# A change to a kernel

A Trainium2 kernel in raw Bass. Each change is traced through the code before it is run; then its result is given, and at the end why.

## The inputs

The reference program's inputs, by name, type and shape:

~~~text
x: float32 [2, 1024, 256]
ctx_512: float32 [2, 64, 128]
g_xattn: float32 [2]
g_ffn: float32 [2]
L0_xattn_ln1_g: float32 [256]
L0_xattn_ln1_b: float32 [256]
L0_xattn_ln2_g: float32 [256]
L0_xattn_ln2_b: float32 [256]
L0_xattn_a1_wq: float32 [16, 256, 32]
L0_xattn_a1_wk: float32 [16, 256, 32]
L0_xattn_a1_wv: float32 [16, 256, 32]
L0_xattn_a1_li1_w: float32 [512, 256]
L0_xattn_a1_li1_b: float32 [256]
L0_xattn_a1_lnx_g: float32 [256]
L0_xattn_a1_lnx_b: float32 [256]
L0_xattn_a1_lny_g: float32 [256]
L0_xattn_a1_lny_b: float32 [256]
L0_xattn_a1_ln3_g: float32 [256]
L0_xattn_a1_ln3_b: float32 [256]
L0_xattn_a1_li2_w: float32 [256, 1024]
L0_xattn_a1_li2_b: float32 [1024]
L0_xattn_a1_li3_w: float32 [1024, 256]
L0_xattn_a1_li3_b: float32 [256]
L0_xattn_a2_wq: float32 [16, 256, 32]
L0_xattn_a2_wk: float32 [16, 128, 32]
L0_xattn_a2_wv: float32 [16, 128, 32]
L0_xattn_a2_li1_w: float32 [512, 256]
L0_xattn_a2_li1_b: float32 [256]
L0_xattn_a2_lnx_g: float32 [256]
L0_xattn_a2_lnx_b: float32 [256]
L0_xattn_a2_lny_g: float32 [128]
L0_xattn_a2_lny_b: float32 [128]
L0_xattn_a2_ln3_g: float32 [256]
L0_xattn_a2_ln3_b: float32 [256]
L0_xattn_a2_li2_w: float32 [256, 1024]
L0_xattn_a2_li2_b: float32 [1024]
L0_xattn_a2_li3_w: float32 [1024, 256]
L0_xattn_a2_li3_b: float32 [256]
L0_ffn_wqkv: float32 [2, 256, 1536]
L0_ffn_q_scale: float32 [2, 64]
L0_ffn_k_scale: float32 [2, 64]
L0_ffn_wo: float32 [2, 512, 256]
L0_ffn_ln_g: float32 [2, 256]
L0_ffn_ln_b: float32 [2, 256]
L0_ffn_w1: float32 [2, 256, 1364]
L0_ffn_b1: float32 [2, 1364]
L0_ffn_w2: float32 [2, 682, 256]
L0_ffn_b2: float32 [2, 256]
L1_xattn_Wq: float32 [256, 256]
L1_xattn_bq: float32 [256]
L1_xattn_Wk: float32 [128, 256]
L1_xattn_bk: float32 [256]
L1_xattn_Wv: float32 [128, 256]
L1_xattn_bv: float32 [256]
L1_xattn_Wo: float32 [256, 256]
L1_xattn_bo: float32 [256]
L1_ffn_norm_weight: float32 [256]
L1_ffn_router_weight: float32 [16, 256]
L1_ffn_router_bias: float32 [16]
L1_ffn_fc1_weight: float32 [16, 1024, 256]
L1_ffn_fc1_bias: float32 [16, 1024]
L1_ffn_fc2_weight: float32 [16, 256, 1024]
L1_ffn_fc2_bias: float32 [16, 256]
~~~

## The kernel

This version passes the check below. Parts that the changes do not touch are left out, as marked.

~~~python
def build(nc, io, out):
    import concourse.bass as bass
    from concourse import mybir
    from collections import namedtuple
    from contextlib import ExitStack
    F32, F16, BF16, U32, I32 = mybir.dt.float32, mybir.dt.float16, mybir.dt.bfloat16, mybir.dt.uint32, mybir.dt.int32
    ALU = mybir.AluOpType
    ACT = mybir.ActivationFunctionType
    X = mybir.AxisListType.X
    P = 128
    B, N, D = io["x"].shape
    TOK = B * N
    NT = TOK // P
    TPB = N // P
    J = 4
    G = NT // J
    GW = J * P
# ... lines 18 to 30 left out
    def sb(name, shape, dt=F32, where=None):
        return (where or stack).enter_context(nc.sbuf_tensor(name, shape, dt))
    def ps(name, shape, where, dt=F32):
        return where.enter_context(nc.psum_tensor(name, shape, dt))
# ... lines 35 to 38 left out
    with stack:
        xres = sb("xres", [P, NT, D])
        x0res = sb("x0res", [P, NT, D])
        ident = sb("ident", [P, P])
# ... lines 43 to 46 left out
        HD = H1 * D1
        MC = HD // P
# ... lines 49 to 57 left out
        def tail_weights(phase, name, c, width=P):
# ... lines 59 to 85 left out
        CT, CD = io["ctx_512"].shape[1:]
# ... lines 87 to 132 left out
        with ExitStack() as c:
# ... lines 134 to 159 left out
            with nc.Block() as block:
# ... lines 161 to 297 left out
                def _(act):
# ... lines 299 to 308 left out
                    def affine(g):
# ... lines 310 to 312 left out
                        for k in range(KD):
                            act.activation(xTs[g % 2][:, k, :], zps[k][:], ACT.Identity, bias=aff[:, 1, k:k + 1],
                                           scale=aff[:, 0, k:k + 1]).then_inc(s.affine_done, 1)
                        for k in range(KD):
                            act.activation(yTs[g % 2][:, k, :], zps[k][:], ACT.Identity, bias=aff[:, 3, k:k + 1],
                                           scale=aff[:, 2, k:k + 1]).then_inc(s.affine_done, 1)
                    def high_part(g, n):
# ... lines 320 to 323 left out
                        act.activation(parts[:, t, 0, m, :], pps[n % 6][:], ACT.Copy,
                                       scale=SCALE1 if t == 0 else 1.0).then_inc(s.hi_done, 1)
# ... lines 326 to 390 left out
        with ExitStack() as c:
            QUAD = 4
            QUADS = B * H1 // QUAD
            UNITS = QUADS * TPB * QUAD
            prob = sb("prob", [P, 3, N], F32, c)
            probT = sb("probT", [P, 6, N], F32, c)
            after = sb("after", [P, P], F32, c)
            negmax = sb("negmax", [P, 4], F32, c)
            rowsum = sb("rowsum", [P, 2, QUAD], F32, c)
            rinv = sb("rinv", [P, 2, QUAD], F32, c)
# ... lines 401 to 403 left out
            def place(n):
# ... lines 405 to 407 left out
            def evac_parts(n):
                j, total = place(n)[2], blocks(n)
                if total <= 4:
                    return [("act" if j % 2 else "dve", 0, total)]
                low, high = ("dve", "act") if total == TPB else ("act", "dve")
# ... lines 413 to 420 left out
            with nc.Block() as block:
# ... lines 422 to 430 left out
                def _(pe):
                    def score(n):
                        quad, i, j = place(n)
                        buf = quad % 2 * QUAD + j
# ... lines 435 to 448 left out
                    def turn(n):
                        i, total = place(n)[1], blocks(n)
# ... lines 451 to 455 left out
                    def weigh(tile):
                        last = tile * QUAD + QUAD - 1
                        quad, i, _ = place(last)
                        total = blocks(last)
                        acc = slots[home(tile)]
                        for who, sem in (("act", s.evac_act), ("dve", s.evac_dve)):
                            if evacuated(who, last):
                                pe.wait_ge(sem, evacuated(who, last))
                        for at in range(total):
                            t = i + 1 + at if at < total - 1 else i
                            if t == i:
                                pe.wait_ge(s.masked, last + 1)
                            for j in range(QUAD):
                                mm = pe.matmul(acc[j * D1:(j + 1) * D1, 512:512 + P], vres[:, quad * QUAD + j, t, :],
                                               probT[:, (tile * QUAD + j) % 6, at * P:(at + 1) * P],
                                               start=(at == 0), stop=(at == total - 1))
                        mm.then_inc(s.pv_done, 1)
                        pe.wait_ge(s.widened, tile + 1)
                        pe.transpose(acc[:, 512 + P:512 + 2 * P], rwide[:, tile % 2, :, :].rearrange("p h d -> p (h d)"),
                                     ident[:]).then_inc(s.r_turned, 1)
# ... lines 476 to 485 left out
                def _(dve):
# ... lines 487 to 491 left out
                    def evacuate(n):
                        for who, lo, hi in evac_parts(n):
                            if who == "dve":
                                dve.wait_ge(s.turned, n + 1)
                                if n >= 6:
                                    dve.wait_ge(s.pv_done, (n - 6) // QUAD + 1)
                                dve.tensor_copy(probT[:, n % 6, lo * P:hi * P], slots[n % 4][:, lo * P:hi * P]).then_inc(s.evac_dve, 1)
# ... lines 499 to 521 left out
                def _(act):
# ... lines 523 to 531 left out
                    def evacuate(n):
                        for who, lo, hi in evac_parts(n):
                            if who == "act":
                                act.wait_ge(s.turned, n + 1)
                                if n >= 6:
                                    act.wait_ge(s.pv_done, (n - 6) // QUAD + 1)
                                act.copy(probT[:, n % 6, lo * P:hi * P], slots[n % 4][:, lo * P:hi * P]).then_inc(s.evac_act, 1)
# ... lines 539 to 552 left out
                def _(pool):
# ... lines 554 to 558 left out
                    for n in range(UNITS):
                        tile, total = n // QUAD, blocks(n)
# ... lines 561 to 574 left out
        def attention_tail(phase, weights, out_T, finish):
# ... lines 576 to 578 left out
            with ExitStack() as c:
# ... lines 580 to 593 left out
                tps = [ps(f"{phase}tps{i}", [P, GW], c) for i in range(4)]
# ... lines 595 to 598 left out
                with nc.Block() as block:
                    @block.gpsimd
                    def _(pool):
# ... lines 602 to 613 left out
                        def sums(g):
# ... lines 615 to 617 left out
                            for j in range(J):
                                pool.tensor_tensor(x1c[:, j, :], x1[:, j, :], x0res[:, g * J + j, :], ALU.add).then_inc(s.sum1, 1)
                            for j in range(J):
                                pool.wait_ge(s.sum1, g * J + j + 1)
                                pool.tensor_tensor(x1c[:, j, :], x1c[:, j, :], b3[:], ALU.add).then_inc(s.sum2, 1)
                        def inverse2(g, q):
                            two = slice(2 * q, 2 * q + 2)
                            pool.wait_ge(s.moments2, g * J + 2 * q + 2)
                            pool.tensor_scalar(var[:, 1, two], mom2[:, two, 1], EPS, None, ALU.add).then_inc(s.var2, 1)
# ... lines 627 to 644 left out
                    def _(dve):
                        def hidden_input(g):
# ... lines 647 to 650 left out
                            for q in range(2):
                                dve.wait_ge(s.p1_done, g * J + 2 * q + 2)
                                dve.tensor_tensor(x1[:, 2 * q:2 * q + 2, :], p1[q][:], xb[:, 2 * q:2 * q + 2, :],
                                                  ALU.add).then_inc(s.x1_done, 1)
# ... lines 655 to 666 left out
                        def result(g):
# ... lines 668 to 670 left out
                            for q in range(2):
                                two = range(2 * q, 2 * q + 2)
                                dve.wait_ge(s.p3_done, g * J + 2 * q + 2)
                                dve.tensor_tensor(y[:, 2 * q:2 * q + 2, :], p3[q][:], x1c[:, 2 * q:2 * q + 2, :],
                                                  ALU.add).then_inc(s.y_done, 1)
                                dve.wait_ge(s.y_done, g * 2 + q + 1)
                                if finish == "gate":
                                    for j in two:
                                        t = g * J + j
                                        dve.scalar_tensor_tensor(out=xres[:, t, :], in0=y[:, j, :], scalar=gate[:, 0:1],
                                                                 in1=xres[:, t, :], op0=ALU.mult, op1=ALU.add).then_inc(s.gated, 1)
# ... lines 682 to 696 left out
                                for j in two:
                                    t = g * J + j
                                    if finish == "norm":
                                        dve.wait_ge(s.scaled, g * J + j + 1)
                                        dve.scalar_tensor_tensor(out=x0res[:, t, :], in0=y[:, j, :], scalar=rs2[:, j:j + 1], in1=nb[:],
                                                                 op0=ALU.mult, op1=ALU.add).then_inc(s.x_out, 1)
# ... lines 703 to 712 left out
                    def _(act):
                        for g in range(G):
                            if g > 0:
                                act.wait_ge(s.h_done, g * FC)
                            for k in range(KD):
                                act.wait_ge(s.z_turned, g * KD + k + 1)
                                act.activation(zT[:, k, :], tps[k][:], ACT.Identity, bias=aff[:, 1, k:k + 1],
                                               scale=aff[:, 0, k:k + 1]).then_inc(s.zT_done, 1)
# ... lines 721 to 727 left out
                    def _(pe):
# ... lines 729 to 736 left out
                        def turn_z(g):
# ... lines 738 to 740 left out
                            for k in range(KD):
                                for j in range(J):
                                    mm = pe.transpose(tps[k][:, j * P:(j + 1) * P], z[:, j, k * P:(k + 1) * P], ident[:])
                                mm.then_inc(s.z_turned, 1)
                        def hidden(g):
                            pe.wait_ge(s.zT_done, g * KD + KD)
                            for f in range(FC):
                                if g * FC + f >= 2:
                                    pe.wait_ge(s.gelu_done, g * FC + f - 1)
                                for k in range(KD):
                                    mm = pe.matmul(tps[2 + f % 2][:], w2[:, k, f * P:(f + 1) * P], zT[:, k, :],
# ... lines 752 to 774 left out
        attention_tail("t1", t1_weights, lambda t, m: ores[:, t // TPB * MC + m, t % TPB * P:(t % TPB + 1) * P], "norm")
        t1ctx.close()
        def cross_attention(phase, H, DK, src, res, weights, affine, biases, scale, ahead):
            W = H * DK
            MC = W // P
            HQ = P // DK
            NW = HQ * CT
            NP2 = H // 2
            WIDE = 2 * DK
            NC = P // WIDE
            LEAD_X, LEAD_Q, LEAD_S = 10, 6, 2
            y, wq, wk, wv, aff, yaff, bq, bk, bv = weights
            with ExitStack() as c:
                yst = sb(phase + "yst", [P, 6], F32, c)
                ymo = sb(phase + "ymo", [P, 2], F32, c)
                yvar = sb(phase + "yvar", [P, 1], F32, c)
                yrs = sb(phase + "yrs", [P, 1], F32, c)
                yn = sb(phase + "yn", [P, CD], F32, c)
                yT = sb(phase + "yT", [P, P], F32, c)
# ... lines 794 to 800 stand in the diff
                vblk = sb(phase + "vblk", [P, B, NP2, 2, DK], F32, c)
                AHEAD = 4
                xst = sb(phase + "xst", [P, AHEAD, 6], F32, c)
                xmo = sb(phase + "xmo", [P, AHEAD, 2], F32, c)
                xvar = sb(phase + "xvar", [P, AHEAD], F32, c)
                xrs = sb(phase + "xrs", [P, AHEAD], F32, c)
                z = sb(phase + "z", [P, 2, D], F32, c)
# ... lines 808 to 825 stand in the diff
                    return n // J * MC + n % J
                def asked(n):
                    return live(n) and n % J < MC
                START = -LEAD_X - AHEAD
                with nc.Block() as block:
                    @block.sync
                    def _(sp):
                        sp.wait_ge(s.next_in, ahead(sp, s.next_in))
                    @block.gpsimd
                    def _(pool):
                        pool.memset(hmask[:], 1.0).then_inc(s.filled, 1)
                        pool.memset(vmask[:], 1.0).then_inc(s.filled, 1)
                        pool.wait_ge(s.filled, 2)
                        def inverse_deviation(t):
                            pool.wait_ge(s.x_moments, t + 1)
                            r = t % AHEAD
                            pool.tensor_scalar(xvar[:, r:r + 1], xmo[:, r, 1:2], EPS, None, ALU.add).then_inc(s.x_var, 1)
                            pool.wait_ge(s.x_var, t + 1)
                            if t >= AHEAD:
                                pool.wait_ge(s.z_done, t - AHEAD + 1)
                            pool.tensor_tensor(xrs[:, r:r + 1], xvar[:, r:r + 1], power[:, 0:1], ALU.pow).then_inc(s.x_rstd, 1)
                        inverse_deviation(0)
                        if affine:
                            pool.wait_ge(s.y_moments, 1)
                            pool.tensor_scalar(yvar[:], ymo[:, 1:2], EPS, None, ALU.add).then_inc(s.y_var, 1)
                            pool.wait_ge(s.y_var, 1)
                            pool.tensor_tensor(yrs[:], yvar[:], power[:, 0:1], ALU.pow).then_inc(s.y_rstd, 1)
                        for t in range(1, 4):
                            inverse_deviation(t)
                        for mask, width, n in ((hmask, DK, HQ), (vmask, CT, 2)):
                            pool.affine_select(out=mask[:], in_=mask[:], compare_op=ALU.is_ge, fill=0.0, base=0,
                                               pattern=[[-width, n]], channel_multiplier=1).then_inc(s.cut, 1)
                        pool.wait_ge(s.cut, 2)
                        for mask, width, n in ((hmask, DK, HQ), (vmask, CT, 2)):
# ... lines 860 to 866 stand in the diff
                        for b in range(B):
                            pool.tensor_tensor(vblk[:, b, :, :, :],
# ... lines 869 to 876 stand in the diff
                            dve.bn_stats(yst[:], y[:]).then_inc(s.y_stats, 1)
                            dve.wait_ge(s.y_stats, 1)
                            dve.bn_aggr(ymo[:], yst[:]).then_inc(s.y_moments, 1)
                        def y_apply():
                            dve.wait_ge(s.y_rstd, 1)
                            dve.tensor_scalar(yn[:], y[:], ymo[:, 0:1], yrs[:, 0:1], ALU.subtract, ALU.mult).then_inc(s.y_done, 1)
                        def duplicate():
                            dve.wait_ge(s.yT_done, 1)
                            dve.tensor_copy(ydup[:], yT[:].rearrange("p (b t) -> p b t", b=B).unsqueeze(2)
# ... lines 886 to 892 stand in the diff
                                    dve.tensor_copy(v[:, b, :], bank[:, 0:W]).then_inc(s.v_done, 1)
                            dve.wait_ge(s.masks_done, 2)
                            dve.wait_ge(s.kT_done, MC)
                            for b in range(B):
                                for m in range(MC):
                                    dve.tensor_tensor(kblk[:, b, m, :, :],
                                                      kT[:, m, b * CT:(b + 1) * CT].unsqueeze(1).to_broadcast([P, HQ, CT]),
                                                      hmask[:].unsqueeze(2).to_broadcast([P, HQ, CT]), ALU.mult).then_inc(s.k_built, 1)
                        def statistics(t):
                            r = t % AHEAD
# ... lines 903 to 905 left out
                        def normalise(t):
                            dve.wait_ge(s.x_rstd, t + 1)
                            if t >= 2:
                                dve.wait_ge(s.z_turned, t - 1)
# ... lines 910 to 939 stand in the diff
                                normalise(it + LEAD_X + 1)
                            if live(it + LEAD_X + AHEAD):
                                statistics(it + LEAD_X + AHEAD)
                            if it == START + 1 and affine:
                                y_apply()
                            if it == -LEAD_X + 1:
                                duplicate()
                            if it == -LEAD_X + 5:
                                blocks()
                    @block.scalar
                    def _(act):
                        def y_out():
                            act.wait_ge(s.y_turned, 1)
                            if affine:
                                act.activation(yT[:], sps[0][:, 0:P], ACT.Identity, bias=yaff[:, 1:2],
                                               scale=yaff[:, 0:1]).then_inc(s.yT_done, 1)
                            else:
                                act.copy(yT[:], sps[0][:, 0:P]).then_inc(s.yT_done, 1)
                        def keys():
                            act.wait_ge(s.kv_made, 1)
                            for m in range(MC):
                                if biases:
                                    act.activation(kT[:, m, :], sps[1][:, m * P:(m + 1) * P], ACT.Identity,
# ... lines 963 to 978 stand in the diff
                            if g >= 2:
                                act.wait_ge(s.q_done, (g - 1) * MC)
                            if affine:
                                for k in range(KD):
                                    ins = act.activation(xT[:, g % 2, k, j * P:(j + 1) * P], zps[:, k * P:(k + 1) * P], ACT.Identity,
                                                         bias=aff[:, 1, k:k + 1], scale=aff[:, 0, k:k + 1])
                                ins.then_inc(s.xT_done, 1)
                            else:
                                act.copy(xT[:, g % 2, :, j * P:(j + 1) * P],
                                         zps[:].rearrange("p (k t) -> p k t", k=KD)).then_inc(s.xT_done, 1)
                        def queries(n):
# ... lines 990 to 992 left out
                                act.wait_ge(s.scores, J * (g - 1))
                            if biases:
                                act.activation(qT[:, g % 2, m, :], qps[:], ACT.Identity, bias=bq[:, m:m + 1]).then_inc(s.qT_done, 1)
# ... lines 996 to 1010 stand in the diff
                    def _(pe):
                        def turn_y():
                            if affine:
                                pe.wait_ge(s.y_done, 1)
                            pe.transpose(sps[0][:, 0:P], yn[:] if affine else y[:], ident[:]).then_inc(s.y_turned, 1)
                        def keys_values():
# ... lines 1017 to 1032 stand in the diff
                                pe.wait_ge(s.xT_done, t)
                            for k in range(KD):
                                mm = pe.transpose(zps[:, k * P:(k + 1) * P], z[:, t % 2, k * P:(k + 1) * P], ident[:])
                            mm.then_inc(s.z_turned, 1)
# ... lines 1037 to 1042 left out
                                mm = pe.matmul(qps[:], wq[:, k, m * P:(m + 1) * P], xT[:, g % 2, k, :],
                                               start=(k == 0), stop=(k == KD - 1))
                            mm.then_inc(s.q_done, 1)
                        def weigh(t):
# ... lines 1047 to 1064 stand in the diff
                            pe.wait_ge(s.qT_done, MC * (g + 1))
# ... lines 1066 to 1090 stand in the diff
        cross_attention("x2", H1, D1, lambda t: x0res[:, t, :], ores, x2_weights, True, None, SCALE1, t2_ahead)
        attention_tail("t2", t2_weights, lambda t, m: ores[:, t // TPB * MC + m, t % TPB * P:(t % TPB + 1) * P], "gate")
        t2ctx.close()
        x2_ctx.close()
        attn.close()
        DEPTH, _, INNER3 = io["L0_ffn_wqkv"].shape
        HL, DL = INNER3 // 3 // io["L0_ffn_q_scale"].shape[1], io["L0_ffn_q_scale"].shape[1]
# ... lines 1098 to 1101 left out
        def local_attention(l, ahead):
            U = 4
            LEAD_QK, LEAD_X = 3, 4
            HB = N + 1
            SHIFT = B * HB + 1
            ph = f"la{l}"
            with ExitStack() as c:
# ... lines 1109 to 1111 left out
                cosr = sb(ph + "cos", [P, TPB, 2, DL], F32, c)
                sinr = sb(ph + "sin", [P, TPB, 2, DL], F32, c)
# ... lines 1114 to 1125 left out
                qT = sb(ph + "qT", [P, HL // 2, P], F32, c)
                kT = sb(ph + "kT", [P, HL // 2, (U + 1) * P], F32, c)
                v = sb(ph + "v", [P, U, INNER], F32, c)
                nmax = sb(ph + "nx", [P, HL], F32, c)
                rsum = sb(ph + "rs", [P, HL], F32, c)
                rinv = sb(ph + "ri", [P, HL], F32, c)
                rwide = sb(ph + "rw", [P, HL, DL], F32, c)
                rT = sb(ph + "rT", [P, INNER], F32, c)
                prob = sb(ph + "pr", [P, HL, 2 * P], F32, c)
                pT = sb(ph + "pT", [P, HL, 2 * P], F32, c)
                oT = sb(ph + "oT", [P, INNER], F32, c)
                bz = ps(ph + "bz", [P, 512], c)
                bqk = ps(ph + "bqk", [P, 2 * INNER], c)
                bv = ps(ph + "bv", [P, INNER], c)
                bs = ps(ph + "bs", [P, 2048], c)
                s = signals(ph, "@next_in @wo_in @w_in @tab_in @built1 @built2 @built3 @tab1 @x_turned @h_done @qk_done "
                            "@squared @ssum_done @norm_done @clipped @rnorm_done @normed @cos_done @sin_done "
                            "@rotated @qk_turned @qT_done @kT_done @scores @max_done @exp_done @rinv_done @widened @r_turned "
                            "@rT_done @blank @shift_done @p_turned @pT_act @pT_dve @v_ready @v_done @pv_done @o_done @wo_done @x_done")
                def heads(half):
                    return range(half * HL // 2, (half + 1) * HL // 2)
                def slot(h):
                    return 4 * (h // 4) + 2 * (h % 2) + h % 4 // 2
                def live(t):
                    return 0 <= t < NT
                with nc.Block() as block:
# ... lines 1152 to 1161 left out
                    def _(pool):
# ... lines 1163 to 1175 left out
                        pool.tensor_copy(identb[:], ident[:]).then_inc(s.built3, 1)
# ... lines 1177 to 1188 left out
                        def widen(t):
                            pool.wait_ge(s.rinv_done, t + 1)
                            if t > 0:
                                pool.wait_ge(s.r_turned, t)
                            pool.tensor_copy(rwide[:], rinv[:].unsqueeze(2).to_broadcast([P, HL, DL])).then_inc(s.widened, 1)
# ... lines 1194 to 1209 left out
                    def _(dve):
                        dve.wait_ge(s.tab_in, 64)
                        for n in range(2):
                            dve.tensor_tensor(cosr[:, :, n, :], cosr[:, :, n, :],
                                              scl[:, n, :].unsqueeze(1).to_broadcast([P, TPB, DL]), ALU.mult).then_inc(s.tab1, 1)
# ... lines 1215 to 1219 left out
                        def inverse(t):
                            dve.wait_ge(s.exp_done, 2 * t + 2)
                            if t > 0:
                                dve.wait_ge(s.widened, t)
                            dve.reciprocal(rinv[:], rsum[:]).then_inc(s.rinv_done, 1)
                        def early_probs(t):
                            dve.wait_ge(s.p_turned, 2 * t + 1)
                            dve.tensor_copy(pT[:, 0:HL // 2, :].rearrange("p s t -> p (s t)"), bs[:, 0:1024]).then_inc(s.pT_dve, 1)
# ... lines 1228 to 1234 left out
                        def rotary_sum(t):
# ... lines 1236 to 1239 left out
                            dve.tensor_tensor(qr[:], qc[:], qs[:], ALU.add).then_inc(s.rotated, 1)
                        def outputs(t):
                            dve.wait_ge(s.pv_done, 2 * t + 2)
                            dve.wait_ge(s.rT_done, t + 1)
                            if t > 0:
                                dve.wait_ge(s.wo_done, t)
                            dve.tensor_tensor(oT[:], bv[:], rT[:], ALU.mult).then_inc(s.o_done, 1)
                        def squares_sum(t):
# ... lines 1248 to 1250 left out
                            dve.tensor_reduce(ssum[:], sq[:].rearrange("p (h d) -> p h d", d=DL), X, ALU.add).then_inc(s.ssum_done, 1)
                        def row_max(t):
                            for half in range(2):
                                dve.wait_ge(s.scores, 2 * t + half + 1)
                                dve.tensor_reduce(nmax[:, half * HL // 2:(half + 1) * HL // 2],
                                                  bs[:, half * 1024:(half + 1) * 1024].rearrange("p (s t) -> p s t", t=2 * P), X, ALU.max,
                                                  negate=True).then_inc(s.max_done, 1)
                        def normalise(t):
# ... lines 1259 to 1261 left out
                            dve.reciprocal(rnorm[:], rnorm[:]).then_inc(s.rnorm_done, 1)
# ... lines 1263 to 1265 left out
                            dve.tensor_tensor(qn[:], bqk[:].rearrange("p (h d) -> p h d", d=DL),
                                              rnorm[:].unsqueeze(2).to_broadcast([P, 2 * HL, DL]), ALU.mult).then_inc(s.normed, 1)
# ... lines 1268 to 1298 left out
                    def _(act):
# ... lines 1300 to 1332 left out
                        def shifted(t):
                            b, at = t // TPB, t % TPB * P
# ... lines 1335 to 1353 left out
                    def _(pe):
                        pe.wait_ge(s.w_in, 16)
                        pe.wait_ge(s.built1, 5)
                        def shifted_rows(t, k):
                            at = t // TPB * HB + t % TPB * P
                            return hT[:, at:at + P] if k == 0 else hT[:, SHIFT - 1 + at:SHIFT - 1 + at + P]
                        def turn_probs(t):
                            for half in range(2):
                                pe.wait_ge(s.exp_done, 2 * t + half + 1)
                                for n, h in enumerate(heads(half)):
                                    for w in range(2):
                                        mm = pe.transpose(bs[:, half * 1024 + n * 256 + w * P:half * 1024 + n * 256 + (w + 1) * P],
                                                          prob[:, h, w * P:(w + 1) * P], ident[:])
                                mm.then_inc(s.p_turned, 1)
# ... lines 1368 to 1382 left out
                        def weigh(t, half):
                            pe.wait_ge(s.pT_act if half else s.pT_dve, t + 1)
                            pe.wait_ge(s.v_done, min(t + LEAD_QK, NT))
                            for m in range(half * 2, half * 2 + 2):
                                for w, ring in enumerate(((t - 1) % U, t % U)):
                                    for e in range(2):
                                        h = 2 * m + e
                                        mm = pe.matmul(bv[DL * e:DL * e + DL, m * P:(m + 1) * P], v[:, ring, h * DL:(h + 1) * DL],
                                                       pT[:, h, w * P:(w + 1) * P], start=(w == 0), stop=(w == 1))
                            mm.then_inc(s.pv_done, 1)
# ... lines 1393 to 1491 left out
        def gated_ffn(l, weights):
            ph = f"lf{l}"
            NF = len(FCH)
            HALF = D // 2
            w1, w2, b1, b2, aff = weights
            with ExitStack() as c:
# ... lines 1498 to 1506 left out
                tps = [ps(f"{ph}t{i}", [P, GW], c) for i in range(2)]
# ... lines 1508 to 1512 left out
                with nc.Block() as block:
                    @block.gpsimd
                    def _(pool):
# ... lines 1516 to 1520 left out
                        def inverse_deviation(g):
                            pool.wait_ge(s.moments, g * J + J)
                            pool.tensor_scalar(var[:], mom[:, :, 1], EPS, None, ALU.add).then_inc(s.var_done, 1)
                            pool.wait_ge(s.var_done, g + 1)
                            pool.tensor_tensor(rs[:], var[:], power[:, 0:J], ALU.pow).then_inc(s.rstd_done, 1)
# ... lines 1526 to 1581 left out
                    def _(act):
                        for g in range(G):
                            if g > 0:
                                act.wait_ge(s.ag_done, g * NF)
                            for k in range(KD):
                                act.wait_ge(s.z_turned, g * KD + k + 1)
                                act.activation(zT[:, k, :], tps[k][:], ACT.Identity, bias=aff[:, 1, k:k + 1],
                                               scale=aff[:, 0, k:k + 1]).then_inc(s.zT_done, 1)
# ... lines 1590 to 1661 left out
        E = io["L1_ffn_router_bias"].shape[0]
# ... lines 1663 to 1680 left out
        CAP = max(1, -(-TOK // E))
# ... lines 1682 to 1693 left out
        with ExitStack() as c:
# ... lines 1695 to 1698 left out
            share = sb("r_share", [P, J], F32, c)
# ... lines 1700 to 1713 left out
            place = sb("place", [P, CAP], F32, c)
# ... lines 1715 to 1718 left out
            low = sb("k_low", [2 * E, 2 * E], F32, c)
# ... lines 1720 to 2075 left out
                    def weigh(e):
                        if e >= 2:
                            dve.wait_ge(s.added, (e - 1) * 16)
                        dve.wait_ge(x_in[e], 16)
                        dve.tensor_copy(gated[:, e % 2, D:AROW], xe[:, e, D + e:D + e + 1]).then_inc(s.gate_done, 1)
                        dve.wait_ge(s.fc2_done, e + 1)
                        dve.tensor_tensor(gated[:, e % 2, 0:D], by[e % 2][:], b2e[:, e, :], ALU.add).then_inc(s.biased, 1)
                        dve.wait_ge(s.biased, e + 1)
                        dve.tensor_scalar(gated[:, e % 2, 0:D], gated[:, e % 2, 0:D], xe[:, e, D + e:D + e + 1], None,
                                          ALU.mult).then_inc(s.weighted, 1)
# ... lines 2086 to 2181 left out
    half = np.arange(0, dim, 2, dtype=np.float32)
# ... lines 2183 to 2187 left out
    scale = (base[None, :] ** power[:, None]).astype(np.float32)
    cos, sin = np.cos(freqs), np.sin(freqs)
    qk_scale = np.float32(8.0)
    two = lambda a, b: np.concatenate([a, b], axis=-1)
# ... lines 2192 to 2198 left out
    same = own[:, None] == own[None, :]
    before = same & (seg[:, None] < seg[None, :])
    slot = np.tile(np.arange(lanes)[None, :], (lanes, 1))
    of = own[:, None] == np.arange(experts)[None, :]
    start = (seg * (tokens // (lanes // experts)))[:, None]
    return np.concatenate([before, same, slot, of, start], axis=1).astype(np.float32)
def kernel(**inputs):
# ... lines 2206 to 2226 left out
    for name, a in given.items():
        arrays["in_" + name] = a
        io[name] = nc.dram_tensor("in_" + name, a.shape, mybir.dt.from_np(a.dtype), kind="ExternalInput").ap()
# ... lines 2230 to 2232 left out
~~~

## The check

Each version is built for the chip and then run in the instruction-level simulator with its race detector on. The run must end, and the outputs must be finite and agree with the reference within bounds. A version can fail by a data race, a semaphore race, a deadlock, NaN or inf, wrong values, a read of memory that it has not written, or a refusal by the build. The simulator fills memory that was never written with NaN and refuses most reads of bytes that still belong to an earlier tile. The race detector takes semaphore waits and drains, with what follows from them, as order. Queue order serves between TensorE's matmuls and transposes, except in the row-tile case below; on another engine it does not order a compute instruction's write after an earlier compute instruction's read, whatever the distance. It also counts as data races, when nothing orders them, two engines on one PSUM bank and 32-partition quadrant, reads included; two matmuls from different row tiles of one tiling mode into one bank and quadrant; and two Pool instructions in which different Q7 cores both read or both write the same 16 partitions, the cores being counted from each operand's start partition. A wait on an engine's compute instruction covers its earlier compute instructions. Most reads of SBUF or PSUM bytes last written under another tensor's name are refused, padding included.

## Change 1, to the kernel above

~~~diff
--- before.py
+++ after.py
@@ -794,7 +794,6 @@
                 ydup = sb(phase + "ydup", [P, B, 2, CT], F32, c)
                 hmask = sb(phase + "hmask", [P, HQ], F32, c)
                 vmask = sb(phase + "vmask", [P, 2], F32, c)
-                ones = sb(phase + "ones", [P, 2, DK], F32, c)
                 kT = sb(phase + "kT", [P, MC, P], F32, c)
                 kblk = sb(phase + "kblk", [P, B, MC, HQ, CT], F32, c)
                 v = sb(phase + "v", [P, B, W], F32, c)
@@ -808,18 +807,20 @@
                 xT = sb(phase + "xT", [P, 2, KD, GW], F32, c)
                 qT = sb(phase + "qT", [P, 2, MC, GW], F32, c)
                 nmax = sb(phase + "nmax", [P, 2, H], F32, c)
-                prob = sb(phase + "prob", [P, 2, H * CT], F32, c)
+                NPB = 3
+                prob = sb(phase + "prob", [P, NPB, H * CT], F32, c)
                 pT = sb(phase + "pT", [P, 2, H * CT], F32, c)
-                rinv = sb(phase + "rinv", [P, MC * P], F32, c)
+                total = sb(phase + "total", [P, 2, H], F32, c)
+                rinv = sb(phase + "rinv", [P, 2, H], F32, c)
                 sps = [ps(f"{phase}s{i}", [P, H * CT], c) for i in range(2)]
                 zps = ps(phase + "z_ps", [P, KD * P], c)
                 qps = ps(phase + "q_ps", [P, GW], c)
                 ops = ps(phase + "o_ps", [P, 512], c)
-                dps = ps(phase + "d_ps", [P, 512], c)
+                tps = ps(phase + "t_ps", [P, 512], c)
                 s = signals(phase, "@next_in @filled @cut @masks_done @y_stats @y_moments @y_var @y_rstd @y_done @y_turned "
                             "@yT_done @ydup_done @kv_made @kT_done @v_done @k_built @v_built @x_stats @x_moments @x_var "
                             "@x_rstd @z_done @z_turned @xT_done @q_done @qT_done @scores @max_done @prob_ready @exp_done "
-                            "@p_turned @pT_done @pv_done @rinv_done @out_done")
+                            "@p_turned @pT_done @pv_done @totalled @rinv_done @shared @out_done")
                 def live(t):
                     return 0 <= t < NT
                 def chunk(n):
@@ -860,7 +861,6 @@
                             pool.affine_select(out=mask[:], in_=mask[:], compare_op=ALU.is_ge, fill=0.0, base=width - 1,
                                                pattern=[[width, n]], channel_multiplier=-1).then_inc(s.masks_done, 1)
                         pool.wait_ge(s.masks_done, 2)
-                        pool.tensor_copy(ones[:], vmask[:].unsqueeze(2).to_broadcast([P, 2, DK])).then_inc(s.v_built, 1)
                         for t in range(4, 8):
                             inverse_deviation(t)
                         pool.wait_ge(s.v_done, B)
@@ -869,8 +869,18 @@
                                                v[:, b, :].rearrange("p (r q d) -> p r q d", r=NP2, q=2),
                                                vmask[:].unsqueeze(1).unsqueeze(3).to_broadcast([P, NP2, 2, DK]),
                                                ALU.mult).then_inc(s.v_built, 1)
-                        for t in range(8, NT):
+                        def share(t):
+                            pool.wait_ge(s.rinv_done, t + 1)
+                            for half in range(2):
+                                part = prob[:, t % NPB, half * 512:(half + 1) * 512].rearrange("p (h t) -> p h t", h=H // 2)
+                                pool.tensor_tensor(part, part, rinv[:, t % 2, half * H // 2:(half + 1) * H // 2].unsqueeze(2)
+                                                   .to_broadcast([P, H // 2, CT]), ALU.mult).then_inc(s.shared, 1)
+                        for t in range(8, LEAD_X + AHEAD):
                             inverse_deviation(t)
+                        for t in range(NT):
+                            share(t)
+                            if live(t + LEAD_X + AHEAD):
+                                inverse_deviation(t + LEAD_X + AHEAD)
                     @block.vector
                     def _(dve):
                         def y_norm():
@@ -886,7 +896,7 @@
                                             .to_broadcast([P, B, 2, CT])).then_inc(s.ydup_done, 1)
                         def blocks():
                             dve.wait_ge(s.kv_made, 1)
-                            for b, bank in enumerate((ops, dps)):
+                            for b, bank in enumerate((ops, tps)):
                                 if biases:
                                     dve.tensor_tensor(v[:, b, :], bank[:, 0:W], bv[:], ALU.add).then_inc(s.v_done, 1)
                                 else:
@@ -910,30 +920,29 @@
                             r = t % AHEAD
                             dve.tensor_scalar(z[:, t % 2, :], src(t), xmo[:, r, 0:1], xrs[:, r:r + 1],
                                               ALU.subtract, ALU.mult).then_inc(s.z_done, 1)
+                        def heads(buf):
+                            return buf.rearrange("p (h t) -> p h t", h=H)
                         def top(t):
                             dve.wait_ge(s.scores, t + 1)
-                            dve.tensor_reduce(nmax[:, t % 2, :], sps[t % 2][:].rearrange("p (h t) -> p h t", h=H),
-                                              X, ALU.max, negate=True).then_inc(s.max_done, 1)
+                            dve.tensor_reduce(nmax[:, t % 2, :], heads(sps[t % 2][:]), X, ALU.max, negate=True).then_inc(s.max_done, 1)
                             dve.wait_ge(s.max_done, t + 1)
-                            if t >= 2:
-                                dve.wait_ge(s.p_turned, 2 * (t - 1))
-                            dve.tensor_tensor(prob[:, t % 2, :].rearrange("p (h t) -> p h t", h=H),
-                                              sps[t % 2][:].rearrange("p (h t) -> p h t", h=H),
+                            if t >= NPB:
+                                dve.wait_ge(s.p_turned, 2 * (t - NPB) + 2)
+                            dve.tensor_tensor(heads(prob[:, t % NPB, :]), heads(sps[t % 2][:]),
                                               nmax[:, t % 2, :].unsqueeze(2).to_broadcast([P, H, CT]),
                                               ALU.add).then_inc(s.prob_ready, 1)
-                        def outputs(t):
-                            dve.wait_ge(s.pv_done, t + 1)
-                            dve.reciprocal(rinv[:], dps[:, 0:MC * P]).then_inc(s.rinv_done, 1)
-                            dve.wait_ge(s.rinv_done, t + 1)
-                            at = t % TPB * P
-                            dve.tensor_tensor(res[:, t // TPB * MC:(t // TPB + 1) * MC, at:at + P],
-                                              ops[:, 0:MC * P].rearrange("p (m t) -> p m t", m=MC),
-                                              rinv[:].rearrange("p (m t) -> p m t", m=MC), ALU.mult).then_inc(s.out_done, 1)
+                        def shares(t):
+                            dve.wait_ge(s.exp_done, t + 1)
+                            dve.tensor_reduce(total[:, t % 2, :], heads(prob[:, t % NPB, :]), X, ALU.add).then_inc(s.totalled, 1)
+                            dve.wait_ge(s.totalled, t + 1)
+                            if t >= 2:
+                                dve.wait_ge(s.shared, 2 * (t - 2) + 2)
+                            dve.reciprocal(rinv[:, t % 2, :], total[:, t % 2, :]).then_inc(s.rinv_done, 1)
                         for it in range(START, NT + 1):
                             if it == START + 1 and affine:
                                 y_norm()
-                            if live(it - 1):
-                                outputs(it - 1)
+                            if live(it):
+                                shares(it)
                             if live(it + 1):
                                 top(it + 1)
                             if live(it + LEAD_X + 1):
@@ -963,16 +972,19 @@
                                                    bias=bk[:, m:m + 1]).then_inc(s.kT_done, 1)
                                 else:
                                     act.copy(kT[:, m, :], sps[1][:, m * P:(m + 1) * P]).then_inc(s.kT_done, 1)
-                        def evacuate(t):
-                            for half in range(2):
-                                act.wait_ge(s.p_turned, 2 * t + half + 1)
-                                if t >= 2:
-                                    act.wait_ge(s.pv_done, t - 1)
-                                act.copy(pT[:, t % 2, half * 512:(half + 1) * 512],
-                                         sps[t % 2][:, half * 512:(half + 1) * 512]).then_inc(s.pT_done, 1)
+                        def evacuate(t, half):
+                            act.wait_ge(s.p_turned, 2 * t + half + 1)
+                            if t >= 2:
+                                act.wait_ge(s.pv_done, t - 1)
+                            act.copy(pT[:, t % 2, half * 512:(half + 1) * 512], tps[:]).then_inc(s.pT_done, 1)
                         def exponent(t):
                             act.wait_ge(s.prob_ready, t + 1)
-                            act.activation(prob[:, t % 2, :], prob[:, t % 2, :], ACT.Exp, scale=scale).then_inc(s.exp_done, 1)
+                            act.activation(prob[:, t % NPB, :], prob[:, t % NPB, :], ACT.Exp, scale=scale).then_inc(s.exp_done, 1)
+                        def outputs(t):
+                            act.wait_ge(s.pv_done, t + 1)
+                            at = t % TPB * P
+                            act.copy(res[:, t // TPB * MC:(t // TPB + 1) * MC, at:at + P],
+                                     ops[:, 0:MC * P].rearrange("p (m t) -> p m t", m=MC)).then_inc(s.out_done, 1)
                         def inputs(t):
                             g, j = t // J, t % J
                             act.wait_ge(s.z_turned, t + 1)
@@ -996,15 +1008,19 @@
                             else:
                                 act.copy(qT[:, g % 2, m, :], qps[:]).then_inc(s.qT_done, 1)
                         y_out()
-                        for it in range(START, NT + 1):
-                            if live(it):
-                                evacuate(it)
+                        for it in range(START, NT + 2):
+                            if live(it - 1):
+                                evacuate(it - 1, 0)
                             if live(it + 1):
                                 exponent(it + 1)
+                            if live(it - 2):
+                                outputs(it - 2)
                             if live(it + LEAD_X):
                                 inputs(it + LEAD_X)
                             if it == -LEAD_X + 3:
                                 keys()
+                            if live(it - 1):
+                                evacuate(it - 1, 1)
                             if asked(it + LEAD_Q):
                                 queries(it + LEAD_Q)
                     @block.tensor
@@ -1017,16 +1033,20 @@
                             pe.wait_ge(s.ydup_done, 1)
                             for m in range(MC):
                                 pe.matmul(sps[1][:, m * P:(m + 1) * P], wk[:, m * P:(m + 1) * P], yT[:], start=True, stop=True)
-                            for b, bank in enumerate((ops, dps)):
+                            for b, bank in enumerate((ops, tps)):
                                 mm = pe.matmul(bank[:, 0:W], ydup[:, b, :, :].rearrange("p r t -> p (r t)"), wv[:],
                                                start=True, stop=True)
                             mm.then_inc(s.kv_made, 1)
-                        def turn_probs(t):
-                            pe.wait_ge(s.exp_done, t + 1)
-                            for half in range(2):
-                                for r in range(half * NP2 // 2, (half + 1) * NP2 // 2):
-                                    mm = pe.transpose(sps[t % 2][:, r * P:(r + 1) * P], prob[:, t % 2, r * P:(r + 1) * P], ident[:])
-                                mm.then_inc(s.p_turned, 1)
+                        def turn_probs(t, half):
+                            pe.wait_ge(s.shared, 2 * t + half + 1)
+                            if t == 0 and half == 0:
+                                pe.wait_ge(s.v_done, B)
+                            if t > 0 or half == 1:
+                                pe.wait_ge(s.pT_done, 2 * t + half)
+                            for r in range(NP2 // 2):
+                                at = (half * NP2 // 2 + r) * P
+                                mm = pe.transpose(tps[:, r * P:(r + 1) * P], prob[:, t % NPB, at:at + P], ident[:])
+                            mm.then_inc(s.p_turned, 1)
                         def turn_z(t):
                             pe.wait_ge(s.z_done, t + 1)
                             if t > 0:
@@ -1047,18 +1067,15 @@
                             b = t // TPB
                             pe.wait_ge(s.pT_done, 2 * t + 2)
                             if t == 0:
-                                pe.wait_ge(s.v_built, B + 1)
+                                pe.wait_ge(s.v_built, B)
                             else:
                                 pe.wait_ge(s.out_done, t)
                             for m in range(MC):
                                 for a in range(NC):
                                     r = a * MC + m
-                                    pe.matmul(ops[a * WIDE:(a + 1) * WIDE, m * P:(m + 1) * P],
-                                              vblk[:, b, r, :, :].rearrange("p q d -> p (q d)"),
-                                              pT[:, t % 2, r * P:(r + 1) * P], start=True, stop=True)
-                            for a in range(NC):
-                                mm = pe.matmul(dps[a * WIDE:(a + 1) * WIDE, 0:MC * P], ones[:].rearrange("p q d -> p (q d)"),
-                                               pT[:, t % 2, a * MC * P:(a + 1) * MC * P], start=True, stop=True)
+                                    mm = pe.matmul(ops[a * WIDE:(a + 1) * WIDE, m * P:(m + 1) * P],
+                                                   vblk[:, b, r, :, :].rearrange("p q d -> p (q d)"),
+                                                   pT[:, t % 2, r * P:(r + 1) * P], start=True, stop=True)
                             mm.then_inc(s.pv_done, 1)
                         def score(t):
                             b, g, j = t // TPB, t // J, t % J
@@ -1066,25 +1083,33 @@
                             if t < 2:
                                 pe.wait_ge(s.k_built, B * MC)
                             else:
-                                pe.wait_ge(s.pT_done, 2 * (t - 1))
-                            for m in range(MC):
-                                mm = pe.matmul(sps[t % 2][:, m * NW:(m + 1) * NW], qT[:, g % 2, m, j * P:(j + 1) * P],
-                                               kblk[:, b, m, :, :].rearrange("p q t -> p (q t)"), start=True, stop=True)
+                                pe.wait_ge(s.prob_ready, t - 1)
+                            HALF, HH = P // 2, HQ // 2
+                            for low in range(2):
+                                for i in range(MC // 2):
+                                    for m, e in ((i, low), (i + MC // 2, 1 - low)):
+                                        at = m * NW + e * HH * CT
+                                        mm = pe.matmul(sps[t % 2][:, at:at + HH * CT],
+                                                       qT[e * HALF:(e + 1) * HALF, g % 2, m, j * P:(j + 1) * P],
+                                                       kblk[e * HALF:(e + 1) * HALF, b, m, e * HH:(e + 1) * HH, :]
+                                                       .rearrange("p q t -> p (q t)"), start=True, stop=True)
                             mm.then_inc(s.scores, 1)
                         turn_y()
-                        for it in range(START, NT):
-                            if live(it):
-                                turn_probs(it)
+                        for it in range(START, NT + 1):
+                            if live(it - 1):
+                                turn_probs(it - 1, 0)
                             if live(it + LEAD_X):
                                 turn_z(it + LEAD_X)
                             if it == -LEAD_X + 3:
                                 keys_values()
                             if asked(it + LEAD_Q):
                                 project(it + LEAD_Q)
-                            if live(it):
-                                weigh(it)
+                            if live(it - 1):
+                                turn_probs(it - 1, 1)
                             if live(it + LEAD_S):
                                 score(it + LEAD_S)
+                            if live(it - 1):
+                                weigh(it - 1)
                 release(s)
         t2ctx = ExitStack()
         t2_weights, t2_ahead = tail_weights("t2", "L0_xattn_a2_", t2ctx, 2 * D1)
~~~

### Trace

1. Hunks in order.
 - `ones` goes.
 - `prob` gets `NPB = 3` slots, `total` appears, `rinv` becomes `[P, 2, H]`, `dps` becomes `tps`, and semaphores `totalled` and `shared` are new.
 - Pool loses the `ones` copy, gains `share(t)`, and interleaves it with `inverse_deviation`.
 - VectorE loses `outputs`, gains `shares`; `top` uses slot `t % NPB`.
 - ScalarE evacuates halves from `tps` and gains `outputs`, with bound `NT + 2`.
 - TensorE has `turn_probs(t, half)` into `tps`, a `weigh` without the sum matmuls, and a `score` of 64-row pieces. Its loop ends at `NT`, and turn and weigh move one trip later.

2. Shapes. In the first attention `acc[j * D1:(j + 1) * D1` with `QUAD = 4` points to D1 = 32. The literals 512 for half a row of `H * CT`, and `yT` `[P, P]` split by `b=B`, fit H = 16, CT = 64, B = 2. So for x2: MC = 4, HQ = 4, NW = 256, NP2 = 8, WIDE = 64, NC = 2. PSUM: `sps` takes two tensors of 4 KiB, thus 4 banks, and `zps`, `qps`, `ops`, `tps` one each: 8 banks, as before. SBUF: `prob` +4096 bytes, `total` +128, `rinv` 2048 to 128, `ones` -256. Net is +2048 bytes per partition; the total cannot be formed from the printed lines.

3. Is `tps` rewritten while it is read? In `keys_values` it holds v for b = 1, which VectorE reads up to `v_done` 2. `turn_probs(0, 0)` waits for `s.v_done, B`. `turn_probs(0, 1)` waits for `pT_done` 1, and `turn_probs(1, 0)` for `pT_done` 2. ScalarE waits for `p_turned` 2t + half + 1. Every handover of that bank is covered by `pe.wait_ge(s.pT_done, 2 * t + half)`.

4. Are `prob` slots safe? `top(3)` writes slot 0 after `p_turned` 2, i.e. both transposes of t = 0. Exp waits for `prob_ready`. `shares` waits for `exp_done`, and `share` for `rinv_done`, which follows the reduce through `totalled`. The transposes wait for `shared` 2t + half + 1. Pool runs in place on one set of 128 partitions with the same start, so its cores keep to their own partitions, and all operands are SBUF. For `rinv`, `shares(2)` waits for `shared` 2 before the reciprocal.

5. Does the reduce into `total` at t = 2 overwrite what reciprocal 0 reads? The `shared` wait comes after the reduce. The reduce itself waits for `exp_done` 3. On ScalarE `exponent(2)` follows `evacuate(0, 0)`, which waited for `p_turned` 1. That came after `shared` 1, and that after `rinv_done` 1. The chain orders it. For `nmax`, `top(2)` waits for `scores` 3, and `score(2)` waited for `prob_ready` 1, so the read in `top(0)` is over. The same wait frees both banks of `sps[0]`.

6. Could the engines block each other? Middle trip, it = 5.
 - TensorE: `turn_probs(4, 0)`, `turn_z(15)`, a projection, `turn_probs(4, 1)`, `score(7)`, `weigh(4)`.
 - ScalarE: `evacuate(4, 0)`, `exponent(6)`, `outputs(3)`, `inputs(15)`, `evacuate(4, 1)`, `queries(11)`.
 - `exponent(6)` needs `top(6)`, whose scores came at TensorE trip 4 and whose `p_turned` 8 also came at trip 4.
 - `outputs(3)` needs `weigh(3)`, trip 4. `weigh(4)` needs `out_done` 4 and `pT_done` 10, both from this ScalarE trip after transposes already issued.
 - Pool: `share(4)` needs `shares(4)` at VectorE trip 4.
 
 First trips: Pool runs `inverse_deviation` to 13 before `share(0)`, and `statistics(13)` comes at it = -1. Last trips: TensorE reaches it = NT with `weigh(NT - 1)`, and ScalarE reaches NT + 1 with `outputs(NT - 1)`. No cycle appears.

7. `weigh`: with `ones` gone, Pool's `v_built` increments number B, and the wait is `s.v_built, B`. `v_built` implies `v_done`, so `ops` is free of v. Later trips wait for `out_done` t. Output starts 0 and 64 are column tiles with all 128 rows. Multiplying by the inverse sum before the transpose gives the same quotient mathematically as dividing after the product.

8. `score`: are the values right? `kblk` is masked by `hmask`, with head q living on partitions 32q to 32q + 31. For e = 1, partitions 64 to 127 pair with heads 2 and 3, written at m * 256 + 128. Each piece is 64 rows by 128 columns with M = 128, and dropping the other half drops only zeros. All 1024 columns are covered once, so the values hold.

9. Which bank and row tile does each piece use? A bank is 512 fp32 columns, so m = 0, 1 lie in bank 0 of `sps[t % 2]` and m = 2, 3 in bank 1. Run for t = 0:
 - low 0, i 0: (m0, e0), bank 0, rows 0 to 63; then (m2, e1), bank 1, rows 64 to 127.
 - low 0, i 1: (m1, e0), bank 0, rows 0 to 63; then (m3, e1), bank 1, rows 64 to 127.
 - low 1, i 0: (m0, e1), bank 0, rows 64 to 127; then (m2, e0), bank 1, rows 0 to 63.
 - low 1, i 1: (m1, e1) and (m3, e0), likewise swapped.
 
 Adjacent pairs within one `low` use different banks. At the swap bank 0 passes from the lower row tile to the upper one. All outputs cover partitions 0 to 127, so all quadrants are shared. There is no wait between the eight matmuls; the only increment is `mm.then_inc(s.scores, 1)` on the last one.

10. Does anything order (m1, e0) before (m0, e1)? The columns are disjoint, but the check counts bank and quadrant. Queue order on TensorE does not serve across row tiles of one tiling mode that write one bank and quadrant. (m3, e1) lies between them, but it is on the upper row tile: it is ordered with (m0, e1), not with (m1, e0). The Trainium skill's PSUM page says different row tiles cannot access one bank at the same time and leaves the synchronisation to software. It reports the collision error or silently wrong sums for such writes. The tensor engine page's in-order completion of matmuls does not lift that exception in the check. The old `score` used all 128 rows per matmul, so it had no such pair. The pair stays unordered, for bank 0 and, through (m3, e1) against (m2, e0), for bank 1.

11. Weighing: buffers, counts and loop order all close. The fault found is in `score`, from its first call: two row tiles of the 64-row mode write one bank and the same quadrants with no semaphore wait between. It is on every schedule in the race detector's terms. What remains open is whether the detector takes the intervening matmul on the other row tile as order. The forecast is a data race on the PSUM bank of `sps[0]`.

Verdict before the run: it fails with a data race (chance of passing: 27 in 100).

### Result

The version failed with a data race.

~~~text
PsumBankConflict: PSUM bank conflict (core 0): PE WRITE(x2s0) and the earlier PE WRITE(x2s0) both use PSUM bank 0, partitions 0-31, and nothing orders them: the earlier instruction is PE instruction #3334 and engine PE is only synchronized with PE instructions through #3327. PSUM collision: two Tensor Engine matmuls from different row tiles (stationary operands at SBUF partitions 0 and 64, tiling mode 64x128) write the same PSUM bank quadrant (partitions 0-127 and 0-127) without ordering. The PE array runs different row tiles of one tiling mode concurrently; on trn2 this is NRT error 1004 (PSUM_COLLISION) at 4 or more fp32 columns per matmul and silently wrong sums at 1-2 columns.
Prior Instruction I-10717 :  PE Matmult out=[dt.float32@x2s0_set+256:[[1024, 128], [1, 128]]] in=[dt.float32@x2kblk_set+256:[[2048, 64], [1, 128]], dt.float32@x2qT_set+512:[[4096, 64], [1, 128]]] start_tensor_calc=True stop_tensor_calc=True tile_size=(64, 128) tile_position=(0, 0) 
Current Instruction I-10719 :  PE Matmult out=[dt.float32@x2s0_set+128:[[1024, 128], [1, 128]]] in=[dt.float32@x2kblk_set+131200:[[2048, 64], [1, 128]], dt.float32@x2qT_set+262144:[[4096, 64], [1, 128]]] start_tensor_calc=True stop_tensor_calc=True tile_size=(64, 128) tile_position=(64, 0) 
~~~

## Trying a fix

Step 10 found it: prior write `x2s0_set+256` is (m1, e0) at row tile 0; current `+128` is (m0, e1) at tile 64, same bank. A repair can order the two `low` passes; one semaphore wait between them covers both banks and keeps the paired tiles.

~~~diff
--- before.py
+++ after.py
@@ -821,5 +821,5 @@
                             "@yT_done @ydup_done @kv_made @kT_done @v_done @k_built @v_built @x_stats @x_moments @x_var "
                             "@x_rstd @z_done @z_turned @xT_done @q_done @qT_done @scores @max_done @prob_ready @exp_done "
-                            "@p_turned @pT_done @pv_done @totalled @rinv_done @shared @out_done")
+                            "@p_turned @pT_done @pv_done @totalled @rinv_done @shared @out_done @half_scored")
                 def live(t):
                     return 0 <= t < NT
@@ -1087,4 +1087,6 @@
                             HALF, HH = P // 2, HQ // 2
                             for low in range(2):
+                                if low:
+                                    pe.wait_ge(s.half_scored, t + 1)
                                 for i in range(MC // 2):
                                     for m, e in ((i, low), (i + MC // 2, 1 - low)):
@@ -1094,4 +1096,6 @@
                                                        kblk[e * HALF:(e + 1) * HALF, b, m, e * HH:(e + 1) * HH, :]
                                                        .rearrange("p q t -> p (q t)"), start=True, stop=True)
+                                if not low:
+                                    mm.then_inc(s.half_scored, 1)
                             mm.then_inc(s.scores, 1)
                         turn_y()
~~~

Each call raises `half_scored` once, on the last matmul of pass 0, and pass 1 waits for t + 1. That covers the earlier matmuls, so each bank changes row tile only after a wait. TensorE waits for work already issued, so no cycle arises. One more semaphore must fit a limit whose total is not printed. A later fault hidden by this one, in the new sharing or evacuation, is the larger risk. Chance of passing: 83 in 100.

The patched version passed the check.

The run confirms that the wait orders the two `low` passes; the patched version was not run on a chip. It cures the fault and keeps both the 64-row pieces and the paired row tiles within a pass. Ordering the two passes is one repair and not the only one: full-height matmuls, as before the change, need no such wait. It gives up the overlap of the first pass with the second in each `score`, and adds a semaphore. No hidden fault in the sharing or evacuation appeared, in the simulator only.

## Why change 1 failed

The deciding rule is printed in the check, and the Trainium skill's PSUM page has it too: different row tiles of one tiling mode may not write one bank and quadrant at once, and software must synchronise them. That queue order does not serve here is the check's statement.

Before the change each matmul of `score` used all 128 rows, so `score` had no second row tile.

A chip could go wrong as well: the page reports error 1004 for colliding writes of this kind at 4 or more columns, and these have 128. No chip run of this pair, with a matmul between its two writes, is shown.

The trace in hindsight. The forecast was right. Steps 9 and 10 decided it, naming the very pair that the message reports. The recount agrees: +2048 bytes of SBUF, `p_turned` 8 for `top(6)`, `statistics(13)` at it = -1. The last sentence of step 3 is too wide: `turn_probs(0, 0)` does not wait for `pT_done`, and its handover rests on `v_done`, as the step says earlier. H = 16 and D1 = 32 in step 2 were inferred, since the line that sets them is left out; the printed strides 1024, 2048 and 4096 fit them. The doubt in step 11 is settled: the intervening matmul on the other row tile gives no order to the detector. The bank 1 pair, (m3, e1) against (m2, e0), was not reported by a run, yet follows from the same arithmetic, and the wait in the patched version orders it too. That version keeps the buffers and waits of steps 3 to 7, and its pass supports their closings in the simulator only.

To carry over. Where matmuls use different row tiles of one tiling mode, list for each its bank, quadrants and stationary start partition, and require that two from different row tiles never write one bank and quadrant without a semaphore wait or a drain that orders them. If a wait is the cure, place it where the banks change row tile, and let its count cover the last earlier matmul of the other row tile in that bank and quadrant.
